# Conditioned transformer layers: quantized MLP, attention, gated feed-forward, hypernetwork adapter

A Trainium2 kernel in raw Bass, and a series of changes to it. Each change is traced through the code, then its result is given.

The kernel keeps all 4096 tokens in the SBUF buffer `X` and runs a chain of phases over it: a Gelu MLP with quantized activations, attention, a Silu feed-forward and a low-rank adapter. The adapter's weights are generated during the MLP phase and stored in the DRAM tensor `scratch`. Each phase is an `nc.Block()` with one program per engine, and `pipeline` unrolls the first and last blocks as Python steps while the middle ones run in pairs inside `Fori`, with `odd` choosing one of two buffer slots. Within a phase the engines are ordered by counting semaphores such as `k_hi_made`, `score_done` and `km_hi_made`, whose waits are written in terms of the block index `n`. Large matmul operands are split into a float32r high part and a low remainder, made mostly on the Scalar engine, GpSimd and the Vector engine.

## The inputs

The reference program's inputs, by name, type and shape:

~~~text
x: float32 [64, 64, 256]
cond_256: float32 [64, 64]
L0_cond_norm_w: float32 [256, 64]
L0_cond_up_w: float32 [2048, 256]
L0_cond_down_w: float32 [256, 1024]
L1_cond_attn_gamma_w: float32 [256, 64]
L1_cond_attn_beta_w: float32 [256, 64]
L1_cond_W_q: float32 [256, 256]
L1_cond_W_k: float32 [256, 256]
L1_cond_W_v: float32 [256, 256]
L1_cond_W_o: float32 [256, 256]
L1_cond_attn_alpha_w: float32 [256, 64]
L1_cond_ffn_gamma_w: float32 [256, 64]
L1_cond_ffn_beta_w: float32 [256, 64]
L1_cond_gate_w: float32 [1024, 256]
L1_cond_hidden_w: float32 [1024, 256]
L1_cond_out_w: float32 [256, 1024]
L1_cond_out_b: float32 [256]
L1_cond_ffn_alpha_w: float32 [256, 64]
L2_cond_weight: float32 [256]
L2_cond_bias: float32 [256]
L2_cond_lin_w: float32 [256, 64]
L2_cond_lin_b: float32 [256]
L3_cond_Wd: float32 [128, 256]
L3_cond_bd: float32 [128]
L3_cond_Wu: float32 [256, 128]
L3_cond_bu: float32 [256]
L3_cond_Wdd: float32 [32768, 64]
L3_cond_bdd: float32 [32768]
L3_cond_Wdu: float32 [32768, 64]
L3_cond_bdu: float32 [32768]
~~~

## The kernel

This version passes the check below. Parts that the changes do not touch are left out, as marked.

~~~python
from contextlib import ExitStack
import numpy as np
import concourse.bass as bass
from concourse import mybir
F32 = mybir.dt.float32
F32R = mybir.dt.float32r
BF16 = mybir.dt.bfloat16
I32 = mybir.dt.int32
ALU = mybir.AluOpType
ACT = mybir.ActivationFunctionType
AX = mybir.AxisListType
P = 128
NB, L, D = 64, 64, 256
C = 64
FF = 1024
BN = 128
DC = D // P
FC = FF // P
TILES = NB * L // P
HYPER = BN * D
MAGIC = 1.5 * 2.0 ** 23
RSQRT_SEED = float(0x5F3759DF)
SCORE_SCALE = (16 / 256) ** 0.5
C_NORM, C_AG, C_AB, C_AA, C_FG, C_FB, C_FA, C_LIN = range(8)
def wait(eng, sem, value):
    if isinstance(value, int) and value <= 0:
        return
    eng.wait_ge(sem, value)
def exists(index, count):
    return not isinstance(index, int) or 0 <= index < count
def at(index, size=1):
    if isinstance(index, int):
        return slice(index, index + size)
    return bass.ds(index, size)
def pipeline(eng, before, blocks, after, body):
    for n in range(-before, 2):
        body(n, n % 2)
    with eng.Fori(1, blocks // 2 - 1) as pair:
        for odd in range(2):
            body(pair * 2 + odd, odd)
    for n in range(blocks - 2, blocks + after):
        body(n, n % 2)
# ... lines 43 to 47 left out
def build(nc, x, cond_t, cond_w, vectors, masks, w_up, w_down, w_attn, w_ffn, w_hyper, w_base, out):
    scratch = nc.dram_tensor("adapter_weights", (P, HYPER), F32, kind="Internal").ap()
    x_tiles = x.rearrange("(i p) d -> p i d", p=P)
    out_tiles = out.rearrange("(i p) d -> p i d", p=P)
    with ExitStack() as whole:
        def sem(name):
            return whole.enter_context(nc.semaphore(name))
        def sbuf(stack, name, shape, dtype=F32):
            return stack.enter_context(nc.sbuf_tensor(name, shape, dtype))
        def psum(stack, name, shape, dtype=F32):
            return stack.enter_context(nc.psum_tensor(name, shape, dtype))
        X = sbuf(whole, "X", [P, TILES, D])
# ... lines 60 to 64 left out
        CT = sbuf(whole, "CT", [P, 8, DC, NB])
# ... lines 66 to 79 left out
        rsqrt_count = [0]
        def rsqrt_all(dve, source, scale, eps):
            half_i, nh, y = newton[:, 0].bitcast(I32), newton[:, 1], newton[:, 2]
            t = newton[:, 0]
# ... lines 84 to 123 left out
        XG = TILES // 4
        with nc.Block() as block:
            @block.sync
            def _(sp):
                for src, dst in ((cond_t, cond_in), (cond_w, condw_in), (vectors, vec), (masks, mask)):
                    sp.dma_start(dst[:, :], src).then_inc(small_in, 16)
                for g in range(4):
                    cols = slice(g * FF // 2, (g + 1) * FF // 2)
                    sp.dma_start(up_in[:, :, cols], w_up[:, :, cols]).then_inc(up_ld[g], 16)
                sp.wait_ge(s_zero, 1)
                for h in range(2):
                    sp.dma_start(cond2[h * C:(h + 1) * C, h * NB:(h + 1) * NB], cond_t).then_inc(cond2_in, 16)
                sp.dma_start(base_in[:, :, :], w_base).then_inc(base_ld, 16)
            @block.gpsimd
            def _(pool):
                pool.memset(cond2[:, :], 0.0).then_inc(s_zero, 1)
                pool.memset(ident[:, :], 0.0).then_inc(s_ident, 1)
                pool.memset(ones[:, :], 1.0).then_inc(s_ones, 1)
                pool.memset(neg_magic[:, :], -MAGIC).then_inc(s_ones, 1)
                pool.wait_ge(s_ident, 1)
                pool.affine_select(out=ident[:, :], in_=ident[:, :], compare_op=ALU.not_equal, fill=1.0,
                                   base=0, pattern=[[-1, P]], channel_multiplier=1).then_inc(s_ident, 1)
                pool.wait_ge(s_hi, 6)
                pool.tensor_tensor(wb_lo[:, :, :, :].rearrange("p a b c -> p (a b c)"), attn_in[:, :],
                                   wb_hi[:, :, :, :].rearrange("p a b c -> p (a b c)").bitcast(F32), ALU.subtract)
            @block.scalar
            def _(act):
                act.dma_start(down_in[:, :], w_down).then_inc(down_ld, 16)
                for g in range(4):
                    act.dma_start(X[:, g * XG:(g + 1) * XG, :], x_tiles[:, g * XG:(g + 1) * XG, :]).then_inc(x_in[g], 16)
                act.dma_start(attn_in[:, :], w_attn).then_inc(attn_ld, 16)
                act.wait_ge(cond2_in, 32)
                act.activation(hc_hi[:, :], cond2[:, :], ACT.Identity).then_inc(s_hi, 1)
                for g in range(4):
                    cols = slice(g * FF // 2, (g + 1) * FF // 2)
                    act.wait_ge(up_ld[g], 16)
                    act.activation(wa_hi[:, :, cols], up_in[:, :, cols], ACT.Identity).then_inc(s_hi, 1)
                act.wait_ge(s_ct, 1)
                for c in range(DC):
                    act.activation(CT[:, C_LIN, c], ct_ps[:, C_LIN, c], ACT.Tanh, bias=lin_b[:, c:c + 1]).then_inc(s_tanh, 1)
                for i in range(TILES // 2):
                    act.wait_ge(x_in[2 * i // XG], 16)
                    if i:
                        act.wait_ge(s_sq, i)
                    act.activation(square[:, 0], X[:, 2 * i], ACT.Square,
                                   accum_out=sumsq[:, 2 * i:2 * i + 1]).then_inc(s_sq, 1)
                act.wait_ge(attn_ld, 16)
                act.activation(wb_hi[:, :, :, :].rearrange("p a b c -> p (a b c)"), attn_in[:, :],
                               ACT.Identity).then_inc(s_hi, 1)
            @block.tensor
            def _(pe):
                pe.wait_ge(small_in, 64)
                for i in range(8):
                    for c in range(DC):
                        ins = pe.matmul(ct_ps[:, i, c], condw_in[:, i * D + c * P:i * D + (c + 1) * P],
                                        cond_in[:, :], start=True, stop=True)
                ins.then_inc(s_ct, 1)
                pe.wait_ge(s_ones, 2)
                pe.wait_ge(s_abs, 1)
                pe.matmul(mean_ps[:, 0:1], ones[:, :], abs_sum[:, :], start=True, stop=True).then_inc(s_wsum, 1)
# ... lines 184 to 224 left out
        with ExitStack() as s:
# ... lines 226 to 257 left out
            BLOCKS = TILES // 4
            with nc.Block() as block:
                @block.sync
                def _(sp):
                    def load(T, r):
                        wait(sp, hy_lo_made, T - 1)
                        sp.dma_start(hy_in[:, r], w_hyper[:, at(T * 1024, 1024)]).then_inc(hy_ld[r], 16)
                    def body(n, odd):
                        for t in range(4):
                            T = n * 4 + t
                            if exists(T, TILES):
                                load(T, t % 2)
                            if exists(T - 3, TILES):
                                wait(sp, hy_ev_act, T - 2)
                                wait(sp, hy_ev_dve, T - 2)
                                sp.dma_start(scratch[:, at((T - 3) * 1024, 1024)],
                                             hy_out[:, (t + 1) % 2]).then_inc(hy_st[(t + 1) % 2], 16)
                    pipeline(sp, 0, BLOCKS, 1, body)
                    for i in range(2):
                        sp.wait_ge(hy_st[i], 16 * TILES // 2)
                @block.gpsimd
                def _(pool):
                    def body(n, odd):
                        for t in range(4):
                            T = n * 4 + t
                            if exists(T, TILES):
                                pool.wait_ge(hy_hi_made, T + 1)
                                wait(pool, hy_done, 2 * (T - 1))
                                pool.tensor_tensor(hy_lo[:, t % 2], hy_in[:, t % 2], hy_hi[:, t % 2].bitcast(F32),
                                                   ALU.subtract).then_inc(hy_lo_made, 1)
                            if t == 2 and exists(n + 1, BLOCKS):
                                wait(pool, hi_made, n + 2)
                                pool.tensor_tensor(h_lo[:, 1 - odd], h[:, :, :], h_hi[:, 1 - odd].bitcast(F32),
                                                   ALU.subtract).then_inc(lo_made, 1)
                    pipeline(pool, 1, BLOCKS, 0, body)
                @block.scalar
                def _(act):
                    act.activation(warm[:, :], neg_magic[:, :], ACT.Gelu)
                    def body(n, odd):
                        for t in range(4):
                            T = n * 4 + t
                            if exists(T - 2, TILES):
                                wait(act, q_turned, T - 1)
                                wait(act, down_done, T - 3)
                                act.activation(q_t[:, t % 2], tr_ps[:, :, :].rearrange("p a (b c) -> p (a b) c", c=P),
                                               ACT.Identity, bias=neg_magic[:, 0:1]).then_inc(qt_made, 1)
                            if exists(T, TILES):
                                act.wait_ge(up_done, 2 * T + 1)
# ... lines 306 to 309 left out
                                wait(act, hy_lo_made, T - 1)
                                act.activation(hy_hi[:, t % 2], hy_in[:, t % 2], ACT.Identity).then_inc(hy_hi_made, 1)
                                act.wait_ge(up_done, 2 * T + 2)
                                wait(act, prod_done, 2 * T)
                                act.activation(gelu[:, 1], u_ps[:, 3], ACT.Gelu).then_inc(gelu_done, 1)
                            if exists(T - 1, TILES):
# ... lines 316 to 319 left out
                                act.activation(hy_out[:, (t + 1) % 2, 0:512], hy_ps[:, :], ACT.Copy,
                                               scale=0.1).then_inc(hy_ev_act, 1)
                            if t == 2 and exists(n + 1, BLOCKS):
                                wait(act, h_made, n + 2)
                                wait(act, up_done, 8 * n)
                                wait(act, lo_made, n)
                                act.activation(h_hi[:, 1 - odd], h[:, :, :], ACT.Identity).then_inc(hi_made, 1)
                            if exists(T - 3, TILES):
                                wait(act, resid_done, T - 2)
# ... lines 329 to 333 left out
                def _(dve):
                    def body(n, odd):
                        for t in range(4):
                            T = n * 4 + t
# ... lines 338 to 356 left out
                            if exists(T - 2, TILES):
                                wait(dve, down_done, T - 1)
                                dve.scalar_tensor_tensor(out=X[:, at(T - 2)], in0=y_ps[:, 0:D].unsqueeze(1),
                                                         scalar=y_scale[:, (t + 2) % 4:(t + 2) % 4 + 1], in1=X[:, at(T - 2)],
                                                         op0=ALU.mult, op1=ALU.add).then_inc(resid_done, 1)
                            if exists(T, TILES):
                                dve.wait_ge(gelu_done, 2 * T + 2)
# ... lines 364 to 374 left out
                            if exists(T, TILES):
# ... lines 376 to 384 left out
                                dve.tensor_scalar(quant[:, r], prod[:, r], q_inv[:, r:r + 1], MAGIC,
                                                  ALU.mult, ALU.add).then_inc(quant_done, 1)
                    pipeline(dve, 1, BLOCKS, 1, body)
                @block.tensor
                def _(pe):
# ... lines 390 to 402 left out
                    def hyper(T, t, half):
                        if half == 0:
                            wait(pe, hy_lo_made, T + 1)
                            wait(pe, hy_ev_dve, T)
                        else:
                            wait(pe, hy_ev_act, T + 1)
                        cols = slice(half * 512, half * 512 + 512)
                        three_pass(pe, hy_ps[:, :], (hc_hi[:, :], hc_lo[:, :]),
                                   (hy_hi[:, t % 2, cols], hy_lo[:, t % 2, cols]), True, True).then_inc(hy_done, 1)
                    def body(n, odd):
                        for t in range(4):
                            T = n * 4 + t
# ... lines 415 to 433 left out
                            if exists(T - 1, TILES):
                                wait(pe, quant_done, T)
                                wait(pe, qt_made, T - 1)
                                wait(pe, h_made, n + (2 if t >= 1 else 1)) if not isinstance(n, int) else \
                                    wait(pe, h_made, min(BLOCKS, n + (2 if t >= 1 else 1)))
                                for f in range(FC):
                                    ins = pe.transpose(tr_ps[:, f // 4, (f % 4) * P:(f % 4 + 1) * P],
                                                       quant[:, (t + 1) % 2, f * P:(f + 1) * P], ident[:, :])
                                ins.then_inc(q_turned, 1)
                                hyper(T - 1, t + 1, 1)
                    pipeline(pe, 1, BLOCKS, 1, body)
        scope_a.close()
        if DEBUG == "A":
            return return_after_a(nc, X, out_tiles, whole)
        scope_bc = ExitStack()
        wc_hi = sbuf(scope_bc, "wc_hi", [P, 6 * FF], F32R)
        wc_lo = sbuf(scope_bc, "wc_lo", [P, 6 * FF], F32R)
        with ExitStack() as s:
            TOK = 256
            SEQ = TOK // L
            BLOCKS = NB // SEQ
            xn = sbuf(s, "b_xn", [P, 2, D])
            h = sbuf(s, "b_h", [P, DC, TOK])
            h_hi = sbuf(s, "b_h_hi", [P, 2, DC, TOK], F32R)
            h_lo = sbuf(s, "b_h_lo", [P, 2, DC, TOK], F32R)
            q_hi = sbuf(s, "b_q_hi", [P, 2, DC * SEQ, 2, L], F32R)
            q_lo = sbuf(s, "b_q_lo", [P, 2, DC * SEQ, 2, L], F32R)
            k_hi = sbuf(s, "b_k_hi", [P, DC * SEQ, L], F32R)
            k_lo = sbuf(s, "b_k_lo", [P, DC * SEQ, L], F32R)
            km_hi = sbuf(s, "b_km_hi", [P, 2, DC * SEQ, 4, L], F32R)
            km_lo = sbuf(s, "b_km_lo", [P, 2, DC * SEQ, 4, L], F32R)
            v_raw = sbuf(s, "b_v_raw", [P, 2, D])
# ... lines 466 to 476 left out
            PIECE = 6 * FF // BLOCKS
# ... lines 478 to 484 left out
            O_SUMS = slice(0, 4 * 34)
            O_TURN = slice(256, 384)
# ... lines 487 to 495 left out
            proj_done, yt_made, y_turned, resid_done, sq_done = (
                sem("b_proj_done"), sem("b_yt_made"), sem("b_y_turned"), sem("b_resid_done"), sem("b_sq_done"))
            v_init, wc_made_hi, wc_made_lo = sem("b_v_init"), sem("b_wc_hi"), sem("b_wc_lo")
            wc_ld = [sem(f"b_wc_ld{i}") for i in range(2)]
            v_in = [sem(f"b_v_in{i}") for i in range(2)]
            with nc.Block() as block:
                @block.sync
                def _(sp):
                    sp.wait_ge(v_init, 3)
                    def body(n, odd):
                        if exists(n, BLOCKS):
                            wait(sp, wc_made_lo, n - 1)
                            sp.dma_start(wc_in[:, odd], w_ffn[:, at(n * PIECE, PIECE)]).then_inc(wc_ld[odd], 16)
                        if exists(n + 1, BLOCKS):
                            wait(sp, pv_done, 4 * n)
                            for two in range(2):
                                wait(sp, v_made, 2 * n + 3 + two)
                                for i in range(2):
                                    for j in range(2):
                                        sp.dma_start(v_bd[j * L:(j + 1) * L, 1 - odd, 2 * two + i, j, 0:16].rearrange("p a b -> p (a b)"),
                                                     v_raw[i * L:(i + 1) * L, two, j * P:(j + 1) * P]).then_inc(v_in[two], 16)
                    pipeline(sp, 1, BLOCKS, 0, body)
                @block.gpsimd
                def _(pool):
                    pool.memset(v_bd[:, :, :, :, :, :].rearrange("p a b c d e -> p (a b c d e)"), 0.0).then_inc(v_init, 1)
                    pool.wait_ge(v_init, 1)
                    for j in range(2):
                        pool.memset(v_bd[j * L:(j + 1) * L, :, :, j, 16].rearrange("p a b c -> p (a b) c"), 1.0).then_inc(v_init, 1)
                    pool.wait_ge(v_init, 3)
                    def body(n, odd):
                        for b in range(SEQ):
                            if b == 3 and exists(n + 2, BLOCKS):
                                wait(pool, hi_made, n + 3)
                                pool.tensor_tensor(h_lo[:, odd], h[:, :, :], h_hi[:, odd].bitcast(F32),
                                                   ALU.subtract).then_inc(lo_made, 1)
                            if b == 1 and exists(n + 1, BLOCKS):
                                wait(pool, k_hi_made, n + 2)
                                wait(pool, score_done, 4 * n)
                                pool.wait_ge(small_in, 64)
                                for j in range(4):
                                    ins = pool.tensor_scalar(km_hi[:, 1 - odd, :, j], k_hi[:, :, :].bitcast(F32),
                                                             mask[:, j:j + 1], 0.0, ALU.mult, ALU.add)
                                ins.then_inc(km_hi_made, 1)
                        if exists(n, BLOCKS):
                            wait(pool, wc_made_hi, n + 1)
                            pool.tensor_tensor(wc_lo[:, at(n * PIECE, PIECE)], wc_in[:, odd],
                                               wc_hi[:, at(n * PIECE, PIECE)].bitcast(F32), ALU.subtract).then_inc(wc_made_lo, 1)
                    pipeline(pool, 2, BLOCKS, 0, body)
                @block.scalar
                def _(act):
                    act.activation(warm[:, :], ident[:, 0:1], ACT.Exp)
                    def body(n, odd):
                        for b in range(SEQ):
                            B = n * SEQ + b
                            if exists(B - 3, NB):
                                m_odd = odd if b == 3 else 1 - odd
                                col = slice(((b + 1) % 4) * L, ((b + 1) % 4) * L + L)
                                wait(act, o_turned, B - 2)
                                if b == 3:
                                    wait(act, proj_done, n - 1)
                                act.activation(o_hi[:, m_odd, :, col], o_ps[:, O_TURN].rearrange("p (a l) -> p a l", l=L),
                                               ACT.Identity).then_inc(o_hi_made, 1)
                            if exists(B - 1, NB):
                                wait(act, p_turned, B)
                                wait(act, pv_done, B - 2)
                                act.activation(prob_t[:, (b + 1) % 2].rearrange("p a b -> p (a b)"), pt_ps[:, :],
                                               ACT.Identity).then_inc(pt_made, 1)
                            if exists(B, NB):
                                wait(act, shift_done, B + 1)
                                wait(act, p_turned, B - 1)
                                act.activation(prob[:, b % 2], shifted[:, b % 2].rearrange("p a b -> p (a b)"),
                                               ACT.Exp).then_inc(exp_done, 1)
                            if b == 0 and exists(n + 1, BLOCKS):
                                wait(act, q_done, n + 2)
                                wait(act, score_done, 4 * n)
                                for half in range(2):
                                    ins = act.activation(q_hi[:, 1 - odd, :, half], g_ps[0][:, :].rearrange("p (a t) -> p a t", t=L),
                                                         ACT.Identity, scale=mask[:, 4 + half:5 + half])
                                ins.then_inc(q_hi_made, 1)
                            if b == 1 and exists(n + 1, BLOCKS):
                                wait(act, k_done, n + 2)
                                wait(act, km_hi_made, n + 1)
                                wait(act, km_lo_made, n + 1)
                                act.activation(k_hi[:, :, :].rearrange("p a b -> p (a b)"), g_ps[1][:, :], ACT.Identity).then_inc(k_hi_made, 1)
                            if b >= 2 and exists(n + 1, BLOCKS):
                                wait(act, v_done, 2 * n + b + 1)
                                wait(act, v_in[b % 2], 64 * (n + 1))
                                act.activation(v_raw[:, b % 2], g_ps[b % 2][:, 0:D], ACT.Identity).then_inc(v_made, 1)
                            if b == 3 and exists(n + 2, BLOCKS):
                                wait(act, h_made, n + 3)
                                wait(act, v_done, 2 * n + 2)
                                wait(act, lo_made, n + 1)
                                act.activation(h_hi[:, odd], h[:, :, :], ACT.Identity).then_inc(hi_made, 1)
                            if b == 1 and exists(n, BLOCKS):
                                wait(act, wc_ld[odd], ((n - odd) // 2 + 1) * 16)
                                act.activation(wc_hi[:, at(n * PIECE, PIECE)], wc_in[:, odd], ACT.Identity).then_inc(wc_made_hi, 1)
                            if b == 2 and exists(n - 2, BLOCKS):
                                wait(act, resid_done, n - 1)
                                wait(act, sq_done, n - 2)
                                for i in range(2):
                                    ins = act.activation(sq[:, i], X[:, at((n - 2) * 2 + i)], ACT.Square,
                                                         accum_out=sumsq[:, at((n - 2) * 2 + i)])
                                ins.then_inc(sq_done, 1)
                    pipeline(act, 2, BLOCKS, 2, body)
                @block.vector
                def _(dve):
                    rsqrt_all(dve, sumsq[:, :], 1.0 / D, 1e-6)
                    def body(n, odd):
                        for b in range(SEQ):
                            B = n * SEQ + b
# ... lines 606 to 611 left out
                            if exists(B, NB):
                                wait(dve, score_done, B + 1)
                                scores = s_ps[b % 2][:, :].rearrange("p (a l) -> p a l", l=L)
                                wait(dve, shift_done, B)
# ... lines 616 to 642 left out
                            if b == 1 and exists(n + 1, BLOCKS):
                                wait(dve, k_hi_made, n + 2)
                                wait(dve, km_lo_made, n + 1)
                                dve.tensor_tensor(k_lo[:, :, :].rearrange("p a b -> p (a b)"), g_ps[1][:, :],
                                                  k_hi[:, :, :].rearrange("p a b -> p (a b)").bitcast(F32), ALU.subtract).then_inc(k_lo_made, 1)
                                wait(dve, k_lo_made, n + 2)
                                for j in range(4):
# ... lines 650 to 652 left out
                            if b == 2 and exists(n + 2, BLOCKS):
# ... lines 654 to 660 left out
                                dve.tensor_tensor(h4, h4, CT[:, C_AB, :, seqs].unsqueeze(3).to_broadcast([P, DC, SEQ, L]),
                                                  ALU.add).then_inc(h_made, 1)
                            if b == 2 and exists(n - 1, BLOCKS):
                                wait(dve, proj_done, n)
# ... lines 665 to 669 left out
                            if b == 3 and exists(n - 1, BLOCKS):
                                wait(dve, y_turned, n)
                                xs = X[:, at((n - 1) * 2, 2)]
                                dve.tensor_tensor(xs, tr_ps[:, :].rearrange("p (i d) -> p i d", d=D), xs, ALU.add).then_inc(resid_done, 1)
                    pipeline(dve, 2, BLOCKS, 1, body)
                @block.tensor
                def _(pe):
# ... lines 677 to 689 left out
                    def body(n, odd):
                        for b in range(SEQ):
                            B = n * SEQ + b
                            if exists(B, NB):
                                if b == 0:
                                    wait(pe, q_lo_made, n + 1)
                                    wait(pe, km_hi_made, n + 1)
                                    wait(pe, km_lo_made, n + 1)
                                wait(pe, shift_done, B - 1)
                                for c in range(DC):
                                    ins = three_pass(pe, s_ps[b % 2][:, c * 256:(c + 1) * 256],
                                                     [m[:, odd, c * SEQ + b].rearrange("p a b -> p (a b)") for m in (q_hi, q_lo)],
                                                     [m[:, odd, c * SEQ + b] for m in (km_hi, km_lo)], True, True)
                                ins.then_inc(score_done, 1)
                            if exists(B - 2, NB):
                                wait(pe, pt_made, B - 1)
# ... lines 706 to 755 left out
                            if exists(B - 2, NB):
                                wait(pe, on_made, B - 1)
                                pe.transpose(o_ps[:, O_TURN], o_norm[:, b % 2].rearrange("p a b -> p (a b)"), ident[:, :]).then_inc(o_turned, 1)
                            if b == 3 and exists(n - 1, BLOCKS):
                                wait(pe, yt_made, n)
                                if exists(n + 2, BLOCKS):
                                    wait(pe, h_made, n + 3)
                                for i in range(2):
                                    for c in range(DC):
                                        ins = pe.transpose(tr_ps[:, i * D + c * P:i * D + (c + 1) * P], y_t[:, c, i * P:(i + 1) * P], ident[:, :])
                                ins.then_inc(y_turned, 1)
                    pipeline(pe, 2, BLOCKS, 1, body)
        if DEBUG == "B":
            scope_bc.close()
            return return_after_a(nc, X, out_tiles, whole)
        wg = [w[:, 0:2 * FF].rearrange("p (c f) -> p c f", c=DC) for w in (wc_hi, wc_lo)]
        wh = [w[:, 2 * FF:4 * FF].rearrange("p (c f) -> p c f", c=DC) for w in (wc_hi, wc_lo)]
        wo = [w[:, 4 * FF:6 * FF].rearrange("p (f d) -> p f d", d=D) for w in (wc_hi, wc_lo)]
        with ExitStack() as s:
            TOK = 512
            SEQ = TOK // L
            BLOCKS = NB // SEQ
            STEPS = BLOCKS * FC
            xn = sbuf(s, "c_xn", [P, 4, D])
            h = sbuf(s, "c_h", [P, DC, TOK])
            h_hi = sbuf(s, "c_h_hi", [P, 2, DC, TOK], F32R)
            h_lo = sbuf(s, "c_h_lo", [P, 2, DC, TOK], F32R)
# ... lines 783 to 795 left out
            with nc.Block() as block:
                @block.gpsimd
                def _(pool):
                    def body(n, odd):
                        if exists(n + 1, BLOCKS):
                            wait(pool, hi_made, n + 2)
                            pool.tensor_tensor(h_lo[:, 1 - odd], h[:, :, :], h_hi[:, 1 - odd].bitcast(F32),
                                               ALU.subtract).then_inc(lo_made, 1)
                    pipeline(pool, 1, BLOCKS, 0, body)
                @block.scalar
                def _(act):
                    act.activation(warm[:, :], ident[:, 0:1], ACT.Silu)
                    def body(n, odd):
                        for m in range(FC):
                            M = n * FC + m
                            if exists(M, STEPS):
                                wait(act, up_done, M + 1)
                                wait(act, prod_done, M - 1)
                                act.activation(silu[:, m % 2], u_ps[:, 2 * (m % 2)], ACT.Silu).then_inc(silu_done, 1)
                            if exists(M - 1, STEPS):
                                wait(act, prod_done, M)
                                wait(act, down_done, M - 4)
                                act.activation(act_hi[:, (m + 3) % 4], act_f[:, (m + 1) % 2], ACT.Identity).then_inc(act_hi_made, 1)
                            if m == 3 and exists(n + 1, BLOCKS):
                                wait(act, h_made, n + 2)
                                wait(act, up_done, FC * n)
                                wait(act, lo_made, n)
                                act.activation(h_hi[:, 1 - odd], h[:, :, :], ACT.Identity).then_inc(hi_made, 1)
                    pipeline(act, 1, BLOCKS, 1, body)
                @block.vector
                def _(dve):
                    rsqrt_all(dve, sumsq[:, :], 1.0 / D, 1e-6)
                    def body(n, odd):
                        for m in range(FC):
                            M = n * FC + m
# ... lines 831 to 845 left out
                            if m == 2 and exists(n + 1, BLOCKS):
# ... lines 847 to 853 left out
                                dve.tensor_tensor(h4, h4, CT[:, C_FB, :, seqs].unsqueeze(3).to_broadcast([P, DC, SEQ, L]),
                                                  ALU.add).then_inc(h_made, 1)
                            if m == 1 and exists(n - 1, BLOCKS):
                                wait(dve, down_done, FC * n)
# ... lines 858 to 864 left out
                            if m == 4 and exists(n - 1, BLOCKS):
                                wait(dve, y_turned, n)
                                xs = X[:, at((n - 1) * 4, 4)]
                                dve.tensor_tensor(xs, tr_ps[:, :, :].rearrange("p a (i d) -> p (a i) d", d=D), xs, ALU.add).then_inc(resid_done, 1)
                            if m == 5 and exists(n - 1, BLOCKS):
                                wait(dve, resid_done, n)
# ... lines 871 to 875 left out
                def _(pe):
                    def body(n, odd):
                        for m in range(FC):
                            M = n * FC + m
# ... lines 880 to 890 left out
                            if exists(M - 2, STEPS):
# ... lines 892 to 895 left out
                                for o in range(DC):
                                    ins = three_pass(pe, y_ps[:, o], (wo[0][:, f, o * P:(o + 1) * P], wo[1][:, f, o * P:(o + 1) * P]),
                                                     (act_hi[:, (m + 2) % 4], act_lo[:, (m + 2) % 4]), f == 0, f == FC - 1)
                                ins.then_inc(down_done, 1)
# ... lines 900 to 905 left out
                                ins.then_inc(norm_turned, 1)
                            if m == 3 and exists(n - 1, BLOCKS):
                                wait(pe, yt_made, n)
                                if exists(n + 1, BLOCKS):
                                    wait(pe, h_made, n + 2)
                                for i in range(4):
                                    for c in range(DC):
                                        ins = pe.transpose(tr_ps[:, i // 2, (i % 2) * D + c * P:(i % 2) * D + (c + 1) * P],
                                                           y_t[:, c, i * P:(i + 1) * P], ident[:, :])
                                ins.then_inc(y_turned, 1)
                    pipeline(pe, 1, BLOCKS, 1, body)
        scope_bc.close()
        if DEBUG == "C":
            return return_after_a(nc, X, out_tiles, whole)
        with ExitStack() as s:
            TOK = 512
            SEQ = TOK // L
            BLOCKS = NB // SEQ
            xn = sbuf(s, "d_xn", [P, 4, D])
            x_t = sbuf(s, "d_x_t", [P, 2, DC, TOK])
            wd = sbuf(s, "d_wd", [P, 2, SEQ, D])
            wu = sbuf(s, "d_wu", [P, 2, SEQ, D])
            down = sbuf(s, "d_down", [P, 2, TOK])
            y_t = sbuf(s, "d_y_t", [P, DC, TOK])
            result = sbuf(s, "d_result", [P, 2, 4, D])
            tr_ps = psum(s, "d_tr_ps", [P, DC, 512])
# ... lines 932 to 940 left out
            with nc.Block() as block:
                @block.sync
                def _(sp):
                    def body(n, odd):
                        if exists(n, BLOCKS):
                            wait(sp, down_done, n - 1)
                            for b in range(SEQ):
                                sp.dma_start(wd[:, odd, b].rearrange("p (c f) -> p c f", c=DC),
                                             scratch[at(n * SEQ + b), :].rearrange("a (c p f) -> (a p) c f", c=DC, p=P)).then_inc(w_ld[odd], 16)
                            wait(sp, up_done, n - 1)
                            sp.dma_start(wu[:, odd], scratch[at(NB + n * SEQ, SEQ), :].rearrange("b (p f) -> p b f", p=P)).then_inc(w_ld[odd], 16)
                        if exists(n - 2, BLOCKS):
                            wait(sp, res_made, n - 1)
                            sp.dma_start(out_tiles[:, at((n - 2) * 4, 4), :], result[:, odd]).then_inc(stored[odd], 16)
                    pipeline(sp, 0, BLOCKS, 2, body)
                    for i in range(2):
                        sp.wait_ge(stored[i], 16 * BLOCKS // 2)
                LOADS = (SEQ + 1) * 16
                @block.gpsimd
                def _(pool):
                    def body(n, odd):
                        if exists(n, BLOCKS):
                            wait(pool, w_ld[odd], ((n - odd) // 2 + 1 if isinstance(n, int) else (n - odd) // 2 + 1) * LOADS)
                            pool.tensor_tensor(wu[:, odd], wu[:, odd], base[:, 1].unsqueeze(1).to_broadcast([P, SEQ, D]),
                                               ALU.add).then_inc(wu_made, 1)
                    pipeline(pool, 0, BLOCKS, 0, body)
                @block.scalar
                def _(act):
                    def body(n, odd):
                        if exists(n, BLOCKS):
                            wait(act, down_done, n + 1)
                            wait(act, up_done, n - 1)
                            act.activation(down[:, odd], dn_ps[:, :], ACT.Relu, bias=b_down).then_inc(relu_done, 1)
                        if exists(n - 1, BLOCKS):
                            wait(act, y_turned, n)
                            if exists(n - 3, BLOCKS):
                                act.wait_ge(stored[1 - odd], ((n - 1 - (1 - odd)) // 2) * 16)
                            act.activation(result[:, 1 - odd], out_ps[:, :, :].rearrange("p a (i d) -> p (a i) d", d=D),
                                           ACT.Copy).then_inc(res_made, 1)
                    pipeline(act, 0, BLOCKS, 1, body)
                @block.vector
                def _(dve):
# ... lines 983 to 995 left out
                    def body(n, odd):
                        if exists(n + 1, BLOCKS):
# ... lines 998 to 1005 left out
                            dve.tensor_tensor(wd[:, nxt], wd[:, nxt], base[:, 0].unsqueeze(1).to_broadcast([P, SEQ, D]),
                                              ALU.add).then_inc(wd_made, 1)
                            wait(dve, norm_turned, n + 2)
                            wait(dve, yt_made, n)
# ... lines 1010 to 1050 left out
                                    ins = pe.matmul(up_ps[(q % 2) * 64:(q % 2 + 1) * 64, q // 2, b * L:(b + 1) * L],
                                                    wu[:, odd, b, q * 64:(q + 1) * 64], down[:, odd, b * L:(b + 1) * L],
                                                    start=True, stop=True)
                            ins.then_inc(up_done, 1)
                            wait(pe, yt_made, n + 1)
                            wait(pe, res_made, n)
                            for i in range(4):
                                for c in range(DC):
                                    ins = pe.transpose(out_ps[:, i // 2, (i % 2) * D + c * P:(i % 2) * D + (c + 1) * P],
                                                       y_t[:, c, i * P:(i + 1) * P], ident[:, :])
                            ins.then_inc(y_turned, 1)
                    pipeline(pe, 1, BLOCKS, 0, body)
DEBUG = ""
def return_after_a(nc, X, out_tiles, whole):
    done = whole.enter_context(nc.semaphore("dbg_done"))
    with nc.Block() as block:
        @block.sync
        def _(sp):
            sp.dma_start(out_tiles, X[:, :, :]).then_inc(done, 16)
            sp.wait_ge(done, 16)
def kernel(**inputs):
    import concourse.bacc as bacc
    from concourse.bass_utils import run_bass_kernel_spmd
    def chunked(w_t):
        return w_t.reshape(-1, P, w_t.shape[1]).transpose(1, 0, 2)
    i = {k: np.asarray(v) for k, v in inputs.items()}
    cond_w = np.concatenate([i["L0_cond_norm_w"], i["L1_cond_attn_gamma_w"], i["L1_cond_attn_beta_w"],
                             i["L1_cond_attn_alpha_w"], i["L1_cond_ffn_gamma_w"], i["L1_cond_ffn_beta_w"],
                             i["L1_cond_ffn_alpha_w"], i["L2_cond_lin_w"]]).T
    vectors = np.concatenate([i["L1_cond_out_b"].reshape(DC, P), i["L2_cond_weight"].reshape(DC, P),
                              i["L2_cond_bias"].reshape(DC, P), i["L2_cond_lin_b"].reshape(DC, P),
                              i["L3_cond_bu"].reshape(DC, P), i["L3_cond_bd"].reshape(1, P)]).T
    row = np.arange(P)
    masks = np.stack([(row % 64) // 16 == j for j in range(4)]
                     + [(row // 64 == half) * SCORE_SCALE for half in range(2)], 1).astype(np.float32)
    wo = i["L1_cond_W_o"].T.reshape(2, 2, 64, D).transpose(1, 0, 2, 3).reshape(2, P, D).transpose(1, 0, 2)
    wv = i["L1_cond_W_v"].T.reshape(D, 8, 2, 16).transpose(0, 2, 3, 1).reshape(D, D)
    w_attn = np.stack([chunked(w) for w in (i["L1_cond_W_q"].T, i["L1_cond_W_k"].T, wv)] + [wo], 1)
    w_ffn = np.concatenate([chunked(i["L1_cond_gate_w"].T).reshape(P, -1), chunked(i["L1_cond_hidden_w"].T).reshape(P, -1),
                            chunked(i["L1_cond_out_w"].T).reshape(P, -1)], 1)
    w_hyper = np.concatenate([i["L3_cond_Wdd"].reshape(BN, D, C).transpose(2, 1, 0).reshape(C, HYPER),
                              i["L3_cond_Wdu"].reshape(D, BN, C).transpose(2, 1, 0).reshape(C, HYPER)])
    w_base = np.stack([chunked(i["L3_cond_Wd"].T).reshape(P, D), chunked(i["L3_cond_bdd"].reshape(BN, D).T).reshape(P, D),
                       i["L3_cond_Wu"].T, i["L3_cond_bdu"].reshape(D, BN).T], 1)
    arrays = {
        "x": i["x"].reshape(NB * L, D), "cond_t": i["cond_256"].T, "cond_w": cond_w, "vectors": vectors,
        "masks": masks, "w_up": chunked(i["L0_cond_up_w"].T), "w_down": chunked(i["L0_cond_down_w"].T).reshape(P, -1),
        "w_attn": w_attn.reshape(P, -1), "w_ffn": w_ffn, "w_hyper": w_hyper, "w_base": w_base,
    }
    arrays = {k: np.ascontiguousarray(a) for k, a in arrays.items()}
    nc = bacc.Bacc("TRN2", target_bir_lowering=False, num_devices=1)
    args = [nc.dram_tensor(k, a.shape, mybir.dt.from_np(a.dtype), kind="ExternalInput").ap() for k, a in arrays.items()]
    out = nc.dram_tensor("out", (NB * L, D), F32, kind="ExternalOutput").ap()
    build(nc, *args, out)
    result = run_bass_kernel_spmd(nc, [arrays], core_ids=[0])
    return result.results[0]["out"].reshape(NB, L, D)
~~~

## The check

Each version is built for the chip and then run in the instruction-level simulator with its race detector on. The run must end, and the outputs must be finite and agree with the reference within bounds. A version can fail by a data race (a PSUM bank conflict among them), a semaphore race, a deadlock, NaN or inf, wrong values, a read of memory that it has not written, or a refusal by the build. The simulator fills memory that was never written with NaN and refuses most reads of bytes that still belong to an earlier tile.

## Change 1, to the kernel above

~~~diff
--- before.py
+++ after.py
@@ -577,6 +577,12 @@
                                 wait(act, km_hi_made, n + 1)
                                 wait(act, km_lo_made, n + 1)
                                 act.activation(k_hi[:, :, :].rearrange("p a b -> p (a b)"), g_ps[1][:, :], ACT.Identity).then_inc(k_hi_made, 1)
+                                wait(act, k_hi_made, n + 2)
+                                wait(act, score_done, 4 * n)
+                                for j in range(4):
+                                    ins = act.activation(km_hi[:, 1 - odd, :, j], k_hi[:, :, :].bitcast(F32), ACT.Identity,
+                                                         scale=mask[:, j:j + 1])
+                                ins.then_inc(km_hi_made, 1)
                             if b >= 2 and exists(n + 1, BLOCKS):
                                 wait(act, v_done, 2 * n + b + 1)
                                 wait(act, v_in[b % 2], 64 * (n + 1))
~~~

The change makes the Scalar engine also compute `km_hi[:, 1 - odd]` from `k_hi` and `mask`, with its own increment of `km_hi_made`, while the GpSimd code that does the same stays. Two things are to be checked: whether the GpSimd and Scalar writes of `km_hi[:, 1 - odd]` are ordered against each other, and whether each wait on `km_hi_made` still implies that every write and read it stands for has finished.

`pipeline` starts both engines at n = -2, and the `km_hi` code first runs at n = -1, where `odd` is 1 and slot `1 - odd` is 0. The Scalar engine completes `k_hi`, which lifts `k_hi_made` to 1, passes its new `wait(act, k_hi_made, n + 2)` at 1 and writes `km_hi[:, 0, :, j]` for j = 0 to 3. GpSimd's `wait(pool, k_hi_made, n + 2)` is released by that same increment, and it writes the same four slices. `score_done` is asked for -4 on both sides, so `wait` emits nothing. Before these writes, no wait on GpSimd covers a Scalar instruction later than the `k_hi` copy, and none on Scalar covers GpSimd's writes. The two writes of each slice are unordered, which is a data race.

`km_hi_made` now rises twice per block, while `wait(act, km_hi_made, n + 1)` and `wait(pe, km_hi_made, n + 1)` count one. At n = 0 Scalar's own increment meets its wait for 1, so that wait no longer implies that GpSimd has finished reading `k_hi`. That second fault needs n = 0; the writes already collide at n = -1.

Verdict: it fails with a data race.

Result: the version failed with a data race.

~~~text
RaceCondition: Single-core race (core 0)
WRITE(b_km_hi) without proper synchronization with prior op WRITE(b_km_hi) which is Activation instruction #237, but this WRITE is only synchronized with Activation instructions through #236.
Prior Instruction I-3895 : ACT Activation wait:S[b_k_hi_made]>=1 out=[dt.float32r@b_km_hi_set:[[4096, 128], [256, 8], [1, 64]]] in=[dt.float32@b_k_hi_set:[[512, 128], [1, 512]], 0, dt.float32@mask_set:[[6, 128], [1, 1]], 0] func=ActivationFunctionType.Identity 
[cut]
~~~

## Change 2, to the kernel above

~~~diff
--- before.py
+++ after.py
@@ -443,8 +443,6 @@
                                 hyper(T - 1, t + 1, 1)
                     pipeline(pe, 1, BLOCKS, 1, body)
         scope_a.close()
-        if DEBUG == "A":
-            return return_after_a(nc, X, out_tiles, whole)
         scope_bc = ExitStack()
         wc_hi = sbuf(scope_bc, "wc_hi", [P, 6 * FF], F32R)
         wc_lo = sbuf(scope_bc, "wc_lo", [P, 6 * FF], F32R)
@@ -531,7 +529,6 @@
                             if b == 1 and exists(n + 1, BLOCKS):
                                 wait(pool, k_hi_made, n + 2)
                                 wait(pool, score_done, 4 * n)
-                                pool.wait_ge(small_in, 64)
                                 for j in range(4):
                                     ins = pool.tensor_scalar(km_hi[:, 1 - odd, :, j], k_hi[:, :, :].bitcast(F32),
                                                              mask[:, j:j + 1], 0.0, ALU.mult, ALU.add)
@@ -577,6 +574,12 @@
                                 wait(act, km_hi_made, n + 1)
                                 wait(act, km_lo_made, n + 1)
                                 act.activation(k_hi[:, :, :].rearrange("p a b -> p (a b)"), g_ps[1][:, :], ACT.Identity).then_inc(k_hi_made, 1)
+                                wait(act, k_hi_made, n + 2)
+                                wait(act, score_done, 4 * n)
+                                for j in range(4):
+                                    ins = act.activation(km_hi[:, 1 - odd, :, j], k_hi[:, :, :].bitcast(F32), ACT.Identity,
+                                                         scale=mask[:, j:j + 1])
+                                ins.then_inc(km_hi_made, 1)
                             if b >= 2 and exists(n + 1, BLOCKS):
                                 wait(act, v_done, 2 * n + b + 1)
                                 wait(act, v_in[b % 2], 64 * (n + 1))
@@ -765,9 +768,6 @@
                                         ins = pe.transpose(tr_ps[:, i * D + c * P:i * D + (c + 1) * P], y_t[:, c, i * P:(i + 1) * P], ident[:, :])
                                 ins.then_inc(y_turned, 1)
                     pipeline(pe, 2, BLOCKS, 1, body)
-        if DEBUG == "B":
-            scope_bc.close()
-            return return_after_a(nc, X, out_tiles, whole)
         wg = [w[:, 0:2 * FF].rearrange("p (c f) -> p c f", c=DC) for w in (wc_hi, wc_lo)]
         wh = [w[:, 2 * FF:4 * FF].rearrange("p (c f) -> p c f", c=DC) for w in (wc_hi, wc_lo)]
         wo = [w[:, 4 * FF:6 * FF].rearrange("p (f d) -> p f d", d=D) for w in (wc_hi, wc_lo)]
@@ -915,8 +915,6 @@
                                 ins.then_inc(y_turned, 1)
                     pipeline(pe, 1, BLOCKS, 1, body)
         scope_bc.close()
-        if DEBUG == "C":
-            return return_after_a(nc, X, out_tiles, whole)
         with ExitStack() as s:
             TOK = 512
             SEQ = TOK // L
@@ -1060,14 +1058,6 @@
                                                        y_t[:, c, i * P:(i + 1) * P], ident[:, :])
                             ins.then_inc(y_turned, 1)
                     pipeline(pe, 1, BLOCKS, 0, body)
-DEBUG = ""
-def return_after_a(nc, X, out_tiles, whole):
-    done = whole.enter_context(nc.semaphore("dbg_done"))
-    with nc.Block() as block:
-        @block.sync
-        def _(sp):
-            sp.dma_start(out_tiles, X[:, :, :]).then_inc(done, 16)
-            sp.wait_ge(done, 16)
 def kernel(**inputs):
     import concourse.bacc as bacc
     from concourse.bass_utils import run_bass_kernel_spmd
~~~

The change removes all `DEBUG` exits with `return_after_a`, drops GpSimd's wait on `small_in`, and adds Scalar-engine writes of `km_hi` that increment `km_hi_made` beside the GpSimd ones. Two things are to be checked: whether the GpSimd and Scalar writes of `km_hi[:, 1 - odd]` are ordered against each other, and whether the waits on `km_hi_made` match the number of increments per block.

Both producers write `km_hi[:, 1 - odd, :, j]` for four values of j, and both run first in body n = -1, which fills slot 0 for block 0. GpSimd's entry condition there is `wait(pool, k_hi_made, n + 2)`, a wait for 1; `wait(pool, score_done, 4 * n)` has a negative value and is dropped. Scalar raises `k_hi_made` to 1 with its copy into `k_hi` and then goes straight on to its four masked Activations. GpSimd is thus ordered after the `k_hi` copy and after nothing that follows it, and Scalar does not wait for GpSimd's slices before it writes its own. Both engines write the same bytes of slot 0 with no order between them, a data race.

Each block now gives `km_hi_made` two increments. Body -1 alone brings it to 2, which is what `wait(pe, km_hi_made, n + 1)` asks for at n = 1, although slot 1 is only filled in body 0. This second fault comes later than the collision in body -1. The dropped `small_in` wait is harmless, since Scalar passed `s_ct`, raised behind `pe.wait_ge(small_in, 64)`, and the `DEBUG` tests go together with their names.

Verdict: it fails with a data race.

Result: the version failed with a data race.

~~~text
RaceCondition: Single-core race (core 0)
WRITE(b_km_hi) without proper synchronization with prior op WRITE(b_km_hi) which is Activation instruction #237, but this WRITE is only synchronized with Activation instructions through #236.
Prior Instruction I-3889 : ACT Activation wait:S[b_k_hi_made]>=1 out=[dt.float32r@b_km_hi_set:[[4096, 128], [256, 8], [1, 64]]] in=[dt.float32@b_k_hi_set:[[512, 128], [1, 512]], 0, dt.float32@mask_set:[[6, 128], [1, 1]], 0] func=ActivationFunctionType.Identity 
[cut]
~~~

## Change 3, to the kernel above

~~~diff
--- before.py
+++ after.py
@@ -528,14 +528,6 @@
                                 wait(pool, hi_made, n + 3)
                                 pool.tensor_tensor(h_lo[:, odd], h[:, :, :], h_hi[:, odd].bitcast(F32),
                                                    ALU.subtract).then_inc(lo_made, 1)
-                            if b == 1 and exists(n + 1, BLOCKS):
-                                wait(pool, k_hi_made, n + 2)
-                                wait(pool, score_done, 4 * n)
-                                pool.wait_ge(small_in, 64)
-                                for j in range(4):
-                                    ins = pool.tensor_scalar(km_hi[:, 1 - odd, :, j], k_hi[:, :, :].bitcast(F32),
-                                                             mask[:, j:j + 1], 0.0, ALU.mult, ALU.add)
-                                ins.then_inc(km_hi_made, 1)
                         if exists(n, BLOCKS):
                             wait(pool, wc_made_hi, n + 1)
                             pool.tensor_tensor(wc_lo[:, at(n * PIECE, PIECE)], wc_in[:, odd],
@@ -577,6 +569,12 @@
                                 wait(act, km_hi_made, n + 1)
                                 wait(act, km_lo_made, n + 1)
                                 act.activation(k_hi[:, :, :].rearrange("p a b -> p (a b)"), g_ps[1][:, :], ACT.Identity).then_inc(k_hi_made, 1)
+                                wait(act, k_hi_made, n + 2)
+                                wait(act, score_done, 4 * n)
+                                for j in range(4):
+                                    ins = act.activation(km_hi[:, 1 - odd, :, j], k_hi[:, :, :].bitcast(F32), ACT.Identity,
+                                                         scale=mask[:, j:j + 1])
+                                ins.then_inc(km_hi_made, 1)
                             if b >= 2 and exists(n + 1, BLOCKS):
                                 wait(act, v_done, 2 * n + b + 1)
                                 wait(act, v_in[b % 2], 64 * (n + 1))
@@ -915,8 +913,6 @@
                                 ins.then_inc(y_turned, 1)
                     pipeline(pe, 1, BLOCKS, 1, body)
         scope_bc.close()
-        if DEBUG == "C":
-            return return_after_a(nc, X, out_tiles, whole)
         with ExitStack() as s:
             TOK = 512
             SEQ = TOK // L
~~~

The change moves the computation of `km_hi` from GpSimd's `tensor_scalar` to Scalar-engine activations scaled by `mask`, and removes the `DEBUG == "C"` exit. Two things are to be checked: whether the Scalar engine's waits on `k_hi_made`, `km_hi_made`, `km_lo_made` and `score_done` can all be met in its new program order, and whether `km_hi_made` still rises once per block, after all four masked copies.

At `b == 1` of body n the Scalar engine meets `wait(act, km_hi_made, n + 1)`. Bodies -1 to n - 1 lie before it, each with one increment now issued on Scalar's own queue, so n + 1 is reached by earlier instructions. `wait(act, km_lo_made, n + 1)` keeps its place, and all new work of body n - 1 is issued ahead of it. `wait(act, k_hi_made, n + 2)` needs the increment on the Activation directly before it. `wait(act, score_done, 4 * n)` repeats a value already passed at `b == 0` under the same `exists(n + 1, BLOCKS)`; 4n scores include block n - 1, the last reader of slot `1 - odd`. Every wait can be met.

The increment sits on the fourth Activation of a strict FIFO queue (the Trainium skill, PSUM page). Bodies -1 to 14 give 16 increments for 16 blocks, and `wait(pe, km_hi_made, n + 1)` matches one each. Columns 0 to 3 of `mask` hold 0 or 1, so `scale` yields the same product; `mask` landed before `s_ct`, which Scalar awaited. `DEBUG` is empty, so the deleted exit was never taken.

Verdict: it passes the check.

Result: the version passed the check.

## Change 4, on top of change 3

~~~diff
--- before.py
+++ after.py
@@ -443,8 +443,6 @@
                                 hyper(T - 1, t + 1, 1)
                     pipeline(pe, 1, BLOCKS, 1, body)
         scope_a.close()
-        if DEBUG == "A":
-            return return_after_a(nc, X, out_tiles, whole)
         scope_bc = ExitStack()
         wc_hi = sbuf(scope_bc, "wc_hi", [P, 6 * FF], F32R)
         wc_lo = sbuf(scope_bc, "wc_lo", [P, 6 * FF], F32R)
@@ -763,9 +761,6 @@
                                         ins = pe.transpose(tr_ps[:, i * D + c * P:i * D + (c + 1) * P], y_t[:, c, i * P:(i + 1) * P], ident[:, :])
                                 ins.then_inc(y_turned, 1)
                     pipeline(pe, 2, BLOCKS, 1, body)
-        if DEBUG == "B":
-            scope_bc.close()
-            return return_after_a(nc, X, out_tiles, whole)
         wg = [w[:, 0:2 * FF].rearrange("p (c f) -> p c f", c=DC) for w in (wc_hi, wc_lo)]
         wh = [w[:, 2 * FF:4 * FF].rearrange("p (c f) -> p c f", c=DC) for w in (wc_hi, wc_lo)]
         wo = [w[:, 4 * FF:6 * FF].rearrange("p (f d) -> p f d", d=D) for w in (wc_hi, wc_lo)]
@@ -1080,8 +1075,7 @@
     masks = np.stack([(row % 64) // 16 == j for j in range(4)]
                      + [(row // 64 == half) * SCORE_SCALE for half in range(2)], 1).astype(np.float32)
     wo = i["L1_cond_W_o"].T.reshape(2, 2, 64, D).transpose(1, 0, 2, 3).reshape(2, P, D).transpose(1, 0, 2)
-    wv = i["L1_cond_W_v"].T.reshape(D, 8, 2, 16).transpose(0, 2, 3, 1).reshape(D, D)
-    w_attn = np.stack([chunked(w) for w in (i["L1_cond_W_q"].T, i["L1_cond_W_k"].T, wv)] + [wo], 1)
+    w_attn = np.stack([chunked(i[f"L1_cond_W_{k}"].T) for k in "qkv"] + [wo], 1)
     w_ffn = np.concatenate([chunked(i["L1_cond_gate_w"].T).reshape(P, -1), chunked(i["L1_cond_hidden_w"].T).reshape(P, -1),
                             chunked(i["L1_cond_out_w"].T).reshape(P, -1)], 1)
     w_hyper = np.concatenate([i["L3_cond_Wdd"].reshape(BN, D, C).transpose(2, 1, 0).reshape(C, HYPER),
~~~

The change removes the `DEBUG` exits for "A" and "B" and packs `w_attn` with the V weights in their original column order instead of the permuted `wv`. Two things are to be checked: whether the column order of `v_raw` matches the order in which the sync DMAs fill `v_bd[..., 0:16]`, and whether the attention output's channel order still matches the row order of `wo`.

`v_raw` is copied column for column from the projection, and the sync DMA moves its columns `j * P:(j + 1) * P` into `v_bd[..., j, 0:16]`, flattened. The 128 columns fill 16 rows of 8, so column 128j + 8c + a lands at index (j, c, a). Heads are 16 channels wide, as the 16-row groups of `masks` show, and row 16 of that axis holds the constant 1.0, so c must run over one head's channels. The permuted `wv` put channel 32a + 16j + c there, which is channel c of head 2a + j. With the original order the place gets channel 128j + 8c + a. As c runs from 0 to 15 the channel steps by 8 through 128 channels, which belong to 8 different heads. Only channels 0 and 255 keep their place.

`wo` is untouched: `reshape(2, 2, 64, D).transpose(1, 0, 2, 3)` moves whole blocks of 64 rows and keeps the head-by-head order inside each. One head's attention weights now multiply values of 8 heads, and no printed line reorders them. The deleted exits were never taken with `DEBUG` empty. The residual carries the wrong attention output into `out`.

Verdict: it gives wrong values.

Result: the version gave wrong values.

~~~text
output 0 (64, 64, 256): relative error 9.578e-01 (under 2e-2 is asked for); farthest at (32, 41, 104): 10.165131568908691 for -9.051706314086914
~~~

## Change 5, to the kernel above

~~~diff
--- before.py
+++ after.py
@@ -531,7 +531,6 @@
                             if b == 1 and exists(n + 1, BLOCKS):
                                 wait(pool, k_hi_made, n + 2)
                                 wait(pool, score_done, 4 * n)
-                                pool.wait_ge(small_in, 64)
                                 for j in range(4):
                                     ins = pool.tensor_scalar(km_hi[:, 1 - odd, :, j], k_hi[:, :, :].bitcast(F32),
                                                              mask[:, j:j + 1], 0.0, ALU.mult, ALU.add)
@@ -915,8 +914,6 @@
                                 ins.then_inc(y_turned, 1)
                     pipeline(pe, 1, BLOCKS, 1, body)
         scope_bc.close()
-        if DEBUG == "C":
-            return return_after_a(nc, X, out_tiles, whole)
         with ExitStack() as s:
             TOK = 512
             SEQ = TOK // L
~~~

The change removes GpSimd's wait on `small_in` before it builds `km_hi`, and deletes the `DEBUG == "C"` early exit. Two things are to be checked: whether the DMA that fills `mask` is ordered before GpSimd's `tensor_scalar` by other waits or by the end of an earlier `nc.Block()`, and whether the deleted exit is never taken in the checked build.

Four sync DMAs fill `cond_in`, `condw_in`, `vec` and `mask`, each adding 16 to `small_in`, so 64 can only mean that all four have landed. `pe.wait_ge(small_in, 64)` opens the tensor program of the first block, and the last matmul of the loop behind it raises `s_ct`. The Scalar engine passes `act.wait_ge(s_ct, 1)` in that block. Much later in its program it issues the Activation that writes `k_hi` and raises `k_hi_made`. GpSimd's `wait(pool, k_hi_made, n + 2)` asks for at least 1, since the code first runs at n = -1. The chain from `mask` to `small_in`, `s_ct`, `k_hi_made` and `tensor_scalar` is therefore complete without the deleted line, and no printed line writes `mask` again.

The other GpSimd waits stay: `score_done` at 4n still guards the slot `1 - odd`, and `pool.wait_ge(v_init, 3)` still separates the memsets from the body.

`DEBUG = ""` is a module-level name, so `DEBUG == "C"` is false whenever `build` runs and the branch emitted nothing. `scope_bc.close()` before it stays, and `return_after_a` remains defined for the two exits that are left.

Verdict: it passes the check.

Result: the version passed the check.
